# A change to a kernel

A Trainium2 kernel in raw Bass. Each change is traced through the code before it is run; then its result is given, and at the end why.

## The inputs

From the reference program:

~~~python
kernel_name = 'mk_xattn_ffn_d1_seqx_r8_8a0d96'
~~~

The reference program's inputs, by name, type and shape:

~~~text
x: float32 [16, 64, 256]
ctx_2048: float32 [16, 64, 256]
L0_xattn_gamma: float32 []
L0_ffn_w_gate: float32 [1024, 256]
L0_ffn_w_up: float32 [1024, 256]
L0_ffn_w_down: float32 [256, 1024]
L0_ffn_ln_weight: float32 [1024]
~~~

## The kernel

This version passes the check below.

~~~python
from contextlib import ExitStack
import concourse.bass as bass
from concourse import mybir
ALU = mybir.AluOpType
ACT = mybir.ActivationFunctionType
AX = mybir.AxisListType
F32 = mybir.dt.float32
BF16 = mybir.dt.bfloat16
P = 128
B, D, L = 16, 64, 256
HEADS = 8
DH = D // HEADS
ROWS = B * D
T = ROWS // P
BH = P // DH
HALF = BH // 2
HID = 1024
PARTS = 3
REP = DH * PARTS
STACK = REP * PARTS
STACK_M = STACK + PARTS
A_BANKS = 3
MBUF = 4
QT, LT, KC = L // P, L // P, L // P
IC = HID // P
NBUF = 3
LAG = 14
RING = 8
GROUP = 4
SCALE = float(DH) ** -0.5
EPS = 1e-5
RMS_EPS = 1e-6
QP = 127.0
ROUND = 12582912.0
N_W = float(HID * L)
DMA = 16
PE_CTX, PE_M, PE_OTR, PE_RET, PE_ATR = 15, 21, 64, 70, 82
PE_G0, PE_G1, PE_HTR0, PE_HTR1, PE_DOWN = 86, 88, 105, 108, 113
ACT_QK1, ACT_QK2, ACT_CTX, ACT_M, ACT_O, ACT_AQ, ACT_AT = -31, -25, 16, 20, 62, 79, 82
ACT_T0, ACT_T1, ACT_SQ, ACT_HQ, ACT_H0, ACT_H1 = 86, 87, 93, 101, 107, 108
DVE_DEN, DVE_NORM, DVE_X1, DVE_LN, DVE_AGGR, DVE_XN, DVE_AMAX = 64, 66, 69, 69, 70, 73, 73
DVE_GU0, DVE_H0, DVE_GU1, DVE_H1, DVE_HMAX, DVE_OUT = 88, 88, 89, 90, 95, 113
POOL_XHAT, POOL_QK1, POOL_QK3, POOL_M, POOL_RSTD = -29, -26, -19, 21, 71
POOL_A, POOL_HW0, POOL_HW1, POOL_CR, POOL_H = 77, 97, 100, 100, 101
SP_STORE, SP_LOAD, SP_OUT = -26, -20, 119
SP_W = (12, 13, 14, 21, 22, 23, 24, 25, 26, 27, 28, 29)
SP_LNW = 50
ACT_WS, WS_STEP, PE_W, DVE_W, POOL_WQ, DVE_WQ, WQ_STEP = 28, 5, 41, 41, 42, 44, 4
PE_WB, WB_STEP, WB_LAG = 45, 2, 0
POOL_INIT, DVE_STATS = 10, 8
BANK_CTX, BANK_M, BANK_OTR, BANK_RET, BANK_ATR, BANK_HTR0, BANK_HTR1, BANK_DOWN, BANK_W = 1, 1, 0, 0, 1, 0, 1, 0, 0
FIRST = -BH
PV_LAG = 2
PERIOD = 2 * BH
LAST = (PERIOD * (T - 1) + SP_OUT) // 2 + 2
N = BH * T
def tile_at(m, r):
    u, rest = divmod(m - r, PERIOD)
    return u if rest == 0 and 0 <= u < T else None
def half_at(m, r):
    k, rest = divmod(m - r, PERIOD // 2)
    return k if rest == 0 and 0 <= k < 2 * T else None
def unit(n):
    t, i = divmod(n, BH)
    return t, i, HALF * (i // HALF) + 2 * (i % GROUP) + (i % HALF) // GROUP
def build(nc, x, ctx_in, gamma, w_gate, w_up, w_down, ln_weight, out):
    q_scratch = nc.dram_tensor("q_scratch", (T, DH, PARTS, BH, L), BF16, kind="Internal").ap()
    k_scratch = nc.dram_tensor("k_scratch", (T, DH, PARTS, BH, L), BF16, kind="Internal").ap()
    x_rows = x.rearrange("(g b) d l -> g (b d) l", g=T)
    ctx_rows = ctx_in.rearrange("(g b) d l -> g (b d) l", g=T)
    out_rows = out.rearrange("(g b) d l -> g (b d) l", g=T)
    with ExitStack() as ctx:
        def sb(name, shape, dt=F32):
            return ctx.enter_context(nc.sbuf_tensor(name, shape, dt))
        def ps(name):
            return ctx.enter_context(nc.psum_tensor(name, [P, 512], F32))
        def sem(name):
            return ctx.enter_context(nc.semaphore(name))
        x_sb = sb("x_sb", [P, T, L])
        c_sb = sb("c_sb", [P, T, L])
        w_sb = sb("w_sb", [P, 3, HID * L // P])
        lnw = sb("lnw", [P, HID])
        gam = sb("gam", [P, 1])
        ident = sb("ident", [P, P])
        ident_b = sb("ident_b", [P, P], BF16)
        ones = sb("ones", [P, P])
        neg_half = sb("neg_half", [P, T])
        minus_one = sb("minus_one", [P, 1])
        stats = sb("stats", [P, T, 6])
        mv = sb("mv", [P, T, 2])
        rstd = sb("rstd", [P, T])
        shift = sb("shift", [P, T - 1])
        xhat = sb("xhat", [P, 2, L])
        rest = sb("rest", [P, 2, L])
        q_parts = sb("q_parts", [P, 2, PARTS, L], BF16)
        k_parts = sb("k_parts", [P, 2, PARTS, L], BF16)
        q_stack = sb("q_stack", [STACK_M, NBUF, BH, L], BF16)
        k_stack = sb("k_stack", [STACK_M, NBUF, BH, L], BF16)
        one_rows = sb("one_rows", [PARTS, L], BF16)
        mneg = sb("mneg", [P, MBUF, HALF * QT])
        mrest = sb("mrest", [P, HALF * QT])
        m_parts = sb("m_parts", [P, 2, PARTS, HALF * QT], BF16)
        mt = sb("mt", [PARTS * HALF * QT, 2, P], BF16)
        probs = sb("probs", [P, RING, LT * L])
        vt = sb("vt", [P, 2, LT, BH // 2, 2, 4 * DH])
        o_sb = sb("o_sb", [P, 2 * L])
        rden = sb("rden", [P, 2, QT, HALF])
        on = sb("on", [P, QT, 2, HALF, DH])
        x1 = sb("x1", [P, 2, L])
        stats2 = sb("stats2", [P, 6])
        mv2 = sb("mv2", [P, 2])
        rstd2 = sb("rstd2", [P, 1])
        xn = sb("xn", [P, L])
        aq = sb("aq", [P, L])
        aT = sb("aT", [P, KC, P], BF16)
        a_max = sb("a_max", [P, 1])
        a_inv = sb("a_inv", [P, 1])
        a_sig = sb("a_sig", [P, 1])
        wsum = sb("wsum", [P, 3])
        wmean = sb("wmean", [P, 3])
        winv = sb("winv", [P, 3])
        whalf = sb("whalf", [P, 1])
        tscale = sb("tscale", [P, 1])
        hscale = sb("hscale", [P, 1])
        hscale2 = sb("hscale2", [P, 1])
        hscale127 = sb("hscale127", [P, 1])
        th = sb("th", [P, 2, 512])
        gu = sb("gu", [P, 2, 512])
        h = sb("h", [P, HID])
        unused = sb("unused", [P, HID * L // P])
        hw = sb("hw", [P, HID])
        hq = sb("hq", [P, HID])
        hT = sb("hT", [P, IC, P], BF16)
        ssq = sb("ssq", [P, 2])
        hvar = sb("hvar", [P, 1])
        hrms = sb("hrms", [P, 1])
        cr = sb("cr", [P, 1])
        cr127 = sb("cr127", [P, 1])
        h_max = sb("h_max", [P, 1])
        h_inv = sb("h_inv", [P, 1])
        h_rec = sb("h_rec", [P, 1])
        h_sig = sb("h_sig", [P, 1])
        yscale = sb("yscale", [P, 1])
        y_sb = sb("y_sb", [P, 2, L])
        wgT = sb("wgT", [P, 2, KC, HID], BF16)
        wdT = sb("wdT", [P, IC, L], BF16)
        psA = [ps(f"psA{i}") for i in range(A_BANKS)]
        psB = [ps("psB0"), ps("psB1")]
        psO = ps("psO")
        psG = ps("psG")
        psU = ps("psU")
        banks = (psG, psU)
        s_x = [sem(f"x_loaded{i}") for i in range(3)]
        s_c = [sem(f"ctx_loaded{i}") for i in range(3)]
        s_w = [sem(f"w_loaded{i}") for i in range(3)]
        s_lnw = sem("lnw_loaded")
        s_rows = sem("rows_of_ones_made")
        s_ident = sem("ident_made")
        s_const = sem("const_made")
        s_vt0 = sem("vt_cleared")
        s_xvar = sem("x_variance")
        s_rstd = sem("x_rstd")
        s_xhat = sem("xhat_made")
        s_p1 = sem("first_part")
        s_r1 = sem("first_rest")
        s_p2 = sem("second_part")
        s_p3 = sem("third_part")
        s_qst = [sem(f"q_stored{i}") for i in range(2)]
        s_kst = [[sem(f"k_part{c}_stored{i}") for i in range(2)] for c in range(PARTS)]
        s_ones = [sem(f"ones_loaded{i}") for i in range(NBUF)]
        s_stack = [sem(f"stack_loaded{i}") for i in range(NBUF)]
        s_a = sem("a_scores")
        s_red = sem("row_max")
        s_ms = sem("max_split")
        s_mt = sem("max_transposed")
        s_mtsb = sem("max_rows_copied")
        s_mrow = [sem(f"max_rows_loaded{i}") for i in range(2)]
        s_b = sem("b_scores")
        s_exp = sem("exps")
        s_pv = sem("outputs_summed")
        s_ctr = sem("ctx_transposed")
        s_vt = sem("vt_ready")
        s_oev = sem("o_copied")
        s_otr = sem("o_transposed")
        s_den = sem("sums_inverted")
        s_on = sem("o_normalised")
        s_ret = sem("ret_transposed")
        s_x1 = sem("x1_made")
        s_stat2 = sem("x1_statistics")
        s_var2 = sem("x1_variance")
        s_rstd2 = sem("x1_rstd")
        s_xn = sem("x1_normalised")
        s_amax = sem("a_max_done")
        s_asig = sem("a_scale")
        s_aq = sem("a_rounded")
        s_atr = sem("a_transposed")
        s_aT = sem("aT_ready")
        s_tsc = sem("tanh_scale")
        s_g = sem("gate_done")
        s_u = sem("up_done")
        s_th = sem("tanh_done")
        s_gu = sem("gate_used")
        s_h = sem("h_done")
        s_ssq = sem("sum_of_squares")
        s_hw = sem("h_weighted")
        s_cr = sem("rms_scale")
        s_hmax = sem("h_max_done")
        s_hsig = sem("h_scale")
        s_ysc = sem("y_scale")
        s_hq = sem("h_rounded")
        s_htr = sem("h_transposed")
        s_hT = sem("hT_ready")
        s_hq_last = sem("h_rounded_dve")
        s_hT_last = sem("hT_ready_dve")
        s_y = sem("down_done")
        s_out = sem("out_made")
        s_st = [sem("out_stored0"), sem("out_stored1")]
        s_ws = sem("w_abs_sums")
        s_wt = sem("w_totals")
        s_wm = sem("w_means")
        s_wr = sem("w_rounded")
        s_wq = sem("w_limited")
        s_wtr = sem("w_transposed")
        s_wT = sem("wT_act")
        s_wTd = sem("wT_dve")
        s_dve = sem("dve_chain")
        s_pool = sem("pool_chain")
        block = ctx.enter_context(nc.Block())
        def gate_up(u, c):
            return (psA[0], psA[1]) if (u, c) == (T - 1, 1) else (psG, psU)
        WB = {PE_WB + WB_STEP * k: k for k in range(12)}
        def store(eng, t, k, c):
            src, dst, done = ((k_parts, k_scratch, s_kst[c]), (q_parts, q_scratch, s_qst))[k]
            eng.dma_start(dst[t, :, c].rearrange("d b l -> b d l"), src[:, t % 2, c, :]).then_inc(done[t % 2], DMA)
        def first_rest(eng, t, k):
            eng.wait_ge(s_p1, 2 * t + k + 1)
            eng.tensor_tensor(rest[:, k, :], (c_sb[:, t, :], xhat[:, t % 2, :])[k], (k_parts, q_parts)[k][:, t % 2, 0, :],
                              ALU.subtract).then_inc(s_r1, 1)
        def third_part(eng, t, k):
            if t >= 2:
                eng.wait_ge((s_kst[2], s_qst)[k][t % 2], (DMA, PARTS * DMA)[k] * (t // 2))
            eng.wait_ge(s_p2, 2 * t + k + 1)
            part = (k_parts, q_parts)[k]
            eng.tensor_tensor(part[:, t % 2, 2, :], rest[:, k, :], part[:, t % 2, 1, :], ALU.subtract).then_inc(s_p3, 1)
        def weigh(eng, u, c):
            eng.wait_ge(s_h, 2 * u + c + 1)
            if u:
                eng.wait_ge(s_hq, u)
            else:
                eng.wait_ge(s_lnw, 2 * DMA)
            half = slice(c * 512, (c + 1) * 512)
            eng.tensor_tensor(hw[:, half], h[:, half], lnw[:, half], ALU.mult).then_inc(s_hw, 1)
        def load_k(eng, t):
            for c in range(PARTS):
                eng.wait_ge(s_kst[c][t % 2], DMA * (t // 2 + 1))
                row = k_scratch[t, :, c].rearrange("d b l -> d (b l)")
                eng.dma_start(k_stack[REP * c:REP * (c + 1), t % NBUF].rearrange("p b l -> p (b l)"),
                              row.unsqueeze(1).to_broadcast([DH, PARTS, BH * L])).then_inc(s_stack[t % NBUF], DMA)
        def load_q(eng, t):
            eng.wait_ge(s_qst[t % 2], PARTS * DMA * (t // 2 + 1))
            rows = q_scratch[t].rearrange("d c b l -> (d c) (b l)")
            for c in range(PARTS):
                eng.dma_start(q_stack[REP * c:REP * (c + 1), t % NBUF].rearrange("p b l -> p (b l)"),
                              rows).then_inc(s_stack[t % NBUF], DMA)
        def load_ones(eng, t):
            eng.dma_start(k_stack[STACK:STACK_M, t],
                          one_rows[:, :].unsqueeze(1).to_broadcast([PARTS, BH, L])).then_inc(s_ones[t], DMA)
        @block.sync
        def _(sp):
            def load_w(k, j):
                wide = w_sb[:, k, :].rearrange("p (c n) -> p c n", c=4)
                if k < 2:
                    rows = (w_gate, w_up)[k].rearrange("(j c p) n -> j p c n", c=2, p=P)[j]
                    sp.dma_start(wide[:, j, :].rearrange("p (c n) -> p c n", c=2), rows).then_inc(s_w[k], DMA)
                else:
                    half = slice(512 * (j % 2), 512 * (j % 2 + 1))
                    sp.dma_start(wide[:, j, :], w_down[P * (j // 2):P * (j // 2 + 1), half]).then_inc(s_w[k], DMA)
            for t in range(2):
                sp.dma_start(c_sb[:, t, :], ctx_rows[t]).then_inc(s_c[t], DMA)
                sp.dma_start(x_sb[:, t, :], x_rows[t]).then_inc(s_x[t], DMA)
            for c in range(PARTS):
                sp.wait_ge((s_p1, s_p2, s_p3)[c], 2)
                store(sp, 0, 1, c)
            load_q(sp, 0)
            sp.wait_ge(s_rows, 1)
            load_ones(sp, 0)
            for m in range(2 * FIRST, 2 * LAST):
                t = tile_at(m, SP_STORE)
                if t:
                    for c in range(PARTS):
                        for k in range(2):
                            sp.wait_ge((s_p1, s_p2, s_p3)[c], 2 * t + k + 1)
                            store(sp, t, k, c)
                t = tile_at(m, SP_LOAD)
                if t:
                    if t >= NBUF:
                        sp.wait_ge(s_b, BH * (t - NBUF + 1))
                    load_k(sp, t)
                    load_q(sp, t)
                    if t < NBUF:
                        load_ones(sp, t)
                if m in SP_W:
                    load_w(*divmod(SP_W.index(m), 4))
                if m == SP_LNW:
                    sp.dma_start(lnw[:, :], ln_weight.partition_broadcast(P)).then_inc(s_lnw, DMA)
                    sp.dma_start(gam[:, :], gamma.partition_broadcast(P)).then_inc(s_lnw, DMA)
                k = half_at(m, ACT_M)
                if k is not None:
                    t, half = divmod(k, 2)
                    sp.wait_ge(s_mtsb, k + 1)
                    sp.dma_start(q_stack[STACK:STACK_M, t % NBUF, half * HALF:(half + 1) * HALF, :]
                                 .rearrange("c b (q l) -> c (b q) l", q=QT), mt[:, k % 2, :]).then_inc(s_mrow[half], DMA)
                u = tile_at(m, SP_OUT)
                if u is not None:
                    sp.wait_ge(s_out, u + 1)
                    sp.dma_start(out_rows[u], y_sb[:, u % 2, :]).then_inc(s_st[u % 2], DMA)
            for i in range(2):
                sp.wait_ge(s_st[i], DMA * (T // 2))
        @block.tensor
        def _(pe):
            read = {}
            def take(bank, reader, count):
                if bank in read:
                    pe.wait_ge(*read[bank])
                read[bank] = (reader, count)
            def keep_clock(count):
                for _ in range(count):
                    pe.matmul(psB[0][:, :], aT[:, 0, :], wgT[:, 0, 0, 0:512], start=True, stop=True)
            pe.wait_ge(s_ident, 2)
            for m in range(2 * FIRST, 2 * LAST):
                n, after = divmod(m, 2)
                if not after and 0 <= n < N:
                    t, i, bh = unit(n)
                    if i == 0:
                        pe.wait_ge(s_stack[t % NBUF], 2 * PARTS * DMA * (t // NBUF + 1))
                    if n >= A_BANKS:
                        pe.wait_ge(s_red, n - A_BANKS + 1)
                    for qt in range(QT):
                        mm = pe.matmul(psA[n % A_BANKS][:, qt * L:(qt + 1) * L],
                                       q_stack[0:STACK, t % NBUF, bh, qt * P:(qt + 1) * P],
                                       k_stack[0:STACK, t % NBUF, bh, :], start=True, stop=True)
                    mm.then_inc(s_a, 1)
                b = n - LAG
                if after and 0 <= b < N:
                    t, i, bh = unit(b)
                    if i % HALF == 0:
                        pe.wait_ge(s_mrow[i // HALF], DMA * (t + 1))
                    if b < NBUF * BH and i == 0:
                        pe.wait_ge(s_ones[t], DMA)
                    if b >= 2:
                        pe.wait_ge(s_exp, b - 1)
                    for lt in range(LT):
                        mm = pe.matmul(psB[b % 2][:, lt * L:(lt + 1) * L],
                                       k_stack[:, t % NBUF, bh, lt * P:(lt + 1) * P],
                                       q_stack[:, t % NBUF, bh, :], start=True, stop=True)
                    mm.then_inc(s_b, 1)
                g = (n - LAG - PV_LAG) // GROUP
                if after and (n - LAG - PV_LAG) % GROUP == GROUP - 1 and 0 <= g < N // GROUP:
                    t, i = divmod(g, BH // GROUP)
                    half, par = divmod(i, 2)
                    pe.wait_ge(s_exp, GROUP * (g + 1))
                    if i == 0:
                        pe.wait_ge(s_vt, 2 * (t + 1))
                        if t:
                            pe.wait_ge(s_oev, t)
                    for lt in range(LT):
                        for j in range(GROUP):
                            mm = pe.matmul(psO[32 * j:32 * (j + 1), half * L:(half + 1) * L],
                                           vt[:, t % 2, lt, half * GROUP + j, par, :],
                                           probs[:, (GROUP * g + j) % RING, lt * L:(lt + 1) * L],
                                           start=(par == 0 and lt == 0), stop=(par == 1 and lt == LT - 1))
                    mm.then_inc(s_pv, 1)
                t = tile_at(m, PE_CTX)
                if t is not None:
                    take(BANK_CTX, s_vt, 2 * (t + 1))
                    pe.wait_ge(s_c[min(t, 2)], DMA)
                    for lt in range(LT):
                        mm = pe.transpose(banks[BANK_CTX][:, lt * P:(lt + 1) * P], c_sb[:, t, lt * P:(lt + 1) * P], ident[:, :])
                    mm.then_inc(s_ctr, 1)
                k = half_at(m, PE_M)
                if k is not None:
                    take(BANK_M, s_mtsb, k + 1)
                    pe.wait_ge(s_ms, k + 1)
                    pe.transpose(banks[BANK_M][0:PARTS * HALF * QT, 0:P // 2].bitcast(BF16),
                                 m_parts[:, k % 2].rearrange("p c n -> p (c n)"), ident_b[:, :]).then_inc(s_mt, 1)
                if m == PE_W:
                    take(BANK_W, s_wm, 1)
                    pe.wait_ge(s_ws, 3)
                    pe.matmul(banks[BANK_W][:, 0:3], ones[:, :], wsum[:, :], start=True, stop=True).then_inc(s_wt, 1)
                if m in WB:
                    k = WB[m]
                    bank = banks[k % 2]
                    take(k % 2, (s_wT, s_wTd)[k % 2], k // 2 + 1)
                    w, r = divmod(k, 4)
                    pe.wait_ge(s_wq, w + 1)
                    for j in range(4):
                        if w < 2:
                            cc, kc = divmod(r, 2)
                            src = w_sb[:, w, (4 * cc + j) * L + kc * P:(4 * cc + j) * L + (kc + 1) * P]
                        else:
                            ic, hc = 2 * r + j // 2, j % 2
                            src = w_sb[:, w, hc * HID + ic * P:hc * HID + (ic + 1) * P]
                        mm = pe.transpose(bank[:, j * P:(j + 1) * P], src, ident[:, :])
                    mm.then_inc(s_wtr, 1)
                u = tile_at(m, PE_OTR)
                if u is not None:
                    take(BANK_OTR, s_on, 2 * (u + 1))
                    pe.wait_ge(s_oev, u + 1)
                    for k in range(4):
                        mm = pe.transpose(banks[BANK_OTR][:, k * P:(k + 1) * P], o_sb[:, k * P:(k + 1) * P], ident[:, :])
                    mm.then_inc(s_otr, 1)
                u = tile_at(m, PE_RET)
                if u is not None:
                    take(BANK_RET, s_x1, u + 1)
                    pe.wait_ge(s_on, 2 * (u + 1))
                    for qt in range(QT):
                        mm = pe.transpose(banks[BANK_RET][:, qt * P:(qt + 1) * P],
                                          on[:, qt].rearrange("p a b d -> p (a b d)"), ident[:, :])
                    mm.then_inc(s_ret, 1)
                u = tile_at(m, PE_ATR)
                if u is not None:
                    take(BANK_ATR, s_aT, u + 1)
                    pe.wait_ge(s_aq, u + 1)
                    for kc in range(KC):
                        mm = pe.transpose(banks[BANK_ATR][:, kc * P:(kc + 1) * P], aq[:, kc * P:(kc + 1) * P], ident[:, :])
                    mm.then_inc(s_atr, 1)
                for c, r in ((0, PE_G0), (1, PE_G1)):
                    u = tile_at(m, r)
                    if u is not None:
                        if c == 0:
                            pe.wait_ge(s_aT, u + 1)
                            pe.wait_ge(s_wT, 6)
                            pe.wait_ge(s_wTd, 6)
                        if (u, c) == (T - 1, 1):
                            pe.wait_ge(s_red, N)
                        for w, bank, done, reader in ((0, gate_up(u, c)[0], s_g, s_gu), (1, gate_up(u, c)[1], s_u, s_h)):
                            if (u, c) != (T - 1, 1):
                                take(w, reader, 2 * u + c + 1)
                            for kc in range(KC):
                                mm = pe.matmul(bank[:, :], aT[:, kc, :], wgT[:, w, kc, c * 512:(c + 1) * 512],
                                               start=(kc == 0), stop=(kc == KC - 1))
                            mm.then_inc(done, 1)
                        if (u, c) == (T - 1, 1):
                            keep_clock(4)
                            pe.wait_ge(s_h, 2 * T - 1)
                            keep_clock(4)
                            pe.wait_ge(s_h, 2 * T)
                            keep_clock(6)
                            pe.wait_ge(s_hmax, T)
                            keep_clock(2)
                for c, r in ((0, PE_HTR0), (1, PE_HTR1)):
                    u = tile_at(m, r)
                    if u is not None:
                        last = (u, c) == (T - 1, 0)
                        pe.wait_ge(*((s_hq, u + 1) if not last else (s_hq_last, 1)))
                        bank = banks[(BANK_HTR0, BANK_HTR1)[c]]
                        take((BANK_HTR0, BANK_HTR1)[c], *((s_hT, min(2 * u + c + 1, 2 * T - 1)) if not last else (s_hT_last, 1)))
                        for j in range(4):
                            ic = 4 * c + j
                            mm = pe.transpose(bank[:, j * P:(j + 1) * P], hq[:, ic * P:(ic + 1) * P], ident[:, :])
                        mm.then_inc(s_htr, 1)
                u = tile_at(m, PE_DOWN)
                if u is not None:
                    take(BANK_DOWN, s_out, u + 1)
                    for ic in range(IC):
                        if ic == 0 and u == T - 1:
                            pe.wait_ge(s_hT_last, 1)
                        elif ic % (IC // 2) == 0:
                            pe.wait_ge(s_hT, min(2 * u + ic // 4 + 1, 2 * T - 1))
                        mm = pe.matmul(banks[BANK_DOWN][:, 0:L], hT[:, ic, :], wdT[:, ic, :], start=(ic == 0), stop=(ic == IC - 1))
                    mm.then_inc(s_y, 1)
        @block.scalar
        def _(act):
            act.wait_ge(s_c[0], DMA)
            act.activation(k_parts[:, 0, 0, :], c_sb[:, 0, :], ACT.Copy).then_inc(s_p1, 1)
            act.wait_ge(s_p1, 1)
            store(act, 0, 0, 0)
            act.wait_ge(s_r1, 1)
            act.activation(k_parts[:, 0, 1, :], rest[:, 0, :], ACT.Copy).then_inc(s_p2, 1)
            act.wait_ge(s_p2, 1)
            store(act, 0, 0, 1)
            act.wait_ge(s_xhat, 1)
            act.activation(q_parts[:, 0, 0, :], xhat[:, 0, :], ACT.Copy).then_inc(s_p1, 1)
            act.wait_ge(s_p3, 1)
            store(act, 0, 0, 2)
            act.wait_ge(s_r1, 2)
            act.activation(q_parts[:, 0, 1, :], rest[:, 1, :], ACT.Copy).then_inc(s_p2, 1)
            act.wait_ge(s_p3, 2)
            load_k(act, 0)
            act.dma_start(x_sb[:, 2:T, :], x_rows[2:T].rearrange("g p l -> p g l")).then_inc(s_x[2], DMA)
            act.dma_start(c_sb[:, 2:T, :], ctx_rows[2:T].rearrange("g p l -> p g l")).then_inc(s_c[2], DMA)
            for m in range(2 * FIRST, 2 * LAST):
                n, after = divmod(m, 2)
                b = n - LAG
                if after and 0 <= b < N:
                    act.wait_ge(s_b, b + 1)
                    if b >= RING:
                        act.wait_ge(s_pv, (b - RING) // GROUP + 1)
                    act.activation(probs[:, b % RING, :], psB[b % 2][:, :], ACT.Exp, scale=SCALE).then_inc(s_exp, 1)
                t = tile_at(m, ACT_QK1)
                if t:
                    if t >= 2:
                        act.wait_ge(s_kst[0][t % 2], DMA * (t // 2))
                        act.wait_ge(s_qst[t % 2], PARTS * DMA * (t // 2))
                    act.wait_ge(s_c[min(t, 2)], DMA)
                    act.activation(k_parts[:, t % 2, 0, :], c_sb[:, t, :], ACT.Copy).then_inc(s_p1, 1)
                    act.wait_ge(s_xhat, t + 1)
                    act.activation(q_parts[:, t % 2, 0, :], xhat[:, t % 2, :], ACT.Copy).then_inc(s_p1, 1)
                t = tile_at(m, ACT_QK2)
                if t:
                    if t >= 2:
                        act.wait_ge(s_kst[1][t % 2], DMA * (t // 2))
                    for k in range(2):
                        act.wait_ge(s_r1, 2 * t + k + 1)
                        act.activation((k_parts, q_parts)[k][:, t % 2, 1, :], rest[:, k, :], ACT.Copy).then_inc(s_p2, 1)
                k, off = divmod(m - ACT_WS, WS_STEP)
                if off == 0 and 0 <= k < 3:
                    act.wait_ge(s_w[k], 4 * DMA)
                    act.activation(unused[:, :], w_sb[:, k, :], ACT.Abs,
                                   accum_out=wsum[:, k:k + 1]).then_inc(s_ws, 1)
                    act.wait_ge(s_ws, k + 1)
                k = half_at(m, ACT_M)
                if k is not None:
                    act.wait_ge(s_mt, k + 1)
                    if k >= 2:
                        act.wait_ge(s_mrow[k % 2], DMA * (k // 2))
                    act.activation(mt[:, k % 2, :], banks[BANK_M][0:PARTS * HALF * QT, 0:P // 2].bitcast(BF16),
                                   ACT.Copy).then_inc(s_mtsb, 1)
                u = tile_at(m, ACT_O)
                if u is not None:
                    act.wait_ge(s_pv, (BH // GROUP) * (u + 1))
                    if u:
                        act.wait_ge(s_otr, u)
                    act.activation(o_sb[:, :], psO[:, :], ACT.Copy).then_inc(s_oev, 1)
                if m - WB_LAG in WB and WB[m - WB_LAG] % 2 == 0:
                    k = WB[m - WB_LAG]
                    act.wait_ge(s_wtr, k + 1)
                    w, r = divmod(k, 4)
                    cc, kc = divmod(r, 2)
                    dst = wgT[:, w, kc, 512 * cc:512 * (cc + 1)] if w < 2 else wdT[:, 2 * r:2 * r + 2, :].rearrange("p a b -> p (a b)")
                    act.activation(dst, psG[:, :], ACT.Identity, bias=-ROUND).then_inc(s_wT, 1)
                u = tile_at(m, ACT_AQ)
                if u is not None:
                    act.wait_ge(s_asig, u + 1)
                    if u:
                        act.wait_ge(s_atr, u)
                    act.activation(aq[:, :], xn[:, :], ACT.Identity, bias=ROUND, scale=a_sig[:, 0:1]).then_inc(s_aq, 1)
                u = tile_at(m, ACT_AT)
                if u is not None:
                    act.wait_ge(s_atr, u + 1)
                    if u:
                        act.wait_ge(s_u, 2 * u)
                    act.activation(aT[:, :, :].rearrange("p a b -> p (a b)"), banks[BANK_ATR][:, 0:KC * P], ACT.Identity,
                                   bias=-ROUND).then_inc(s_aT, 1)
                for c, r in ((0, ACT_T0), (1, ACT_T1)):
                    u = tile_at(m, r)
                    if u is not None:
                        act.wait_ge(s_g, 2 * u + c + 1)
                        act.wait_ge(s_tsc, u + 1)
                        if u:
                            act.wait_ge(s_gu, 2 * u + c - 1)
                        act.activation(th[:, c, :], gate_up(u, c)[0][:, :], ACT.Tanh, scale=tscale[:, 0:1]).then_inc(s_th, 1)
                u = tile_at(m, ACT_SQ)
                if u is not None:
                    if u:
                        act.wait_ge(s_cr, u)
                    if u < T - 1:
                        act.wait_ge(s_h, 2 * u + 2)
                        act.activation(unused[:, 0:HID], h[:, :], ACT.Square, accum_out=ssq[:, 0:1]).then_inc(s_ssq, 1)
                    else:
                        for c in range(2):
                            act.wait_ge(s_h, 2 * u + c + 1)
                            act.activation(unused[:, c * 512:(c + 1) * 512], h[:, c * 512:(c + 1) * 512], ACT.Square,
                                           accum_out=ssq[:, c:c + 1]).then_inc(s_ssq, 1)
                u = tile_at(m, ACT_HQ)
                if u is not None:
                    act.wait_ge(s_hsig, u + 1)
                    if u:
                        act.wait_ge(s_htr, 2 * u)
                    first = 0 if u < T - 1 else HID // 2
                    act.activation(hq[:, first:HID], hw[:, first:HID], ACT.Identity, bias=ROUND,
                                   scale=h_sig[:, 0:1]).then_inc(s_hq, 1)
                for c, r, bank in ((0, ACT_H0, banks[BANK_HTR0]), (1, ACT_H1, banks[BANK_HTR1])):
                    u = tile_at(m, r)
                    if u is not None and (u, c) != (T - 1, 0):
                        act.wait_ge(s_htr, 2 * u + c + 1)
                        if u:
                            act.wait_ge(s_y, u)
                        act.activation(hT[:, 4 * c:4 * c + 4, :].rearrange("p a b -> p (a b)"), bank[:, :],
                                       ACT.Identity, bias=-ROUND).then_inc(s_hT, 1)
                t = tile_at(m, ACT_CTX)
                if t is not None:
                    act.wait_ge(s_ctr, t + 1)
                    act.wait_ge(s_vt0, 4)
                    if t >= 2:
                        act.wait_ge(s_pv, (BH // GROUP) * (t - 1))
                    src = banks[BANK_CTX][:, 0:LT * P].rearrange("p (a b i d) -> p a b i d", a=LT, i=2, d=DH)
                    for i in range(2):
                        act.activation(vt[:, t % 2, :, :, i, 2 * DH * i:2 * DH * i + DH], src[:, :, :, i, :],
                                       ACT.Copy).then_inc(s_vt, 1)
        @block.vector
        def _(dve):
            links = [0]
            def link(ins):
                links[0] += 1
                ins.then_inc(s_dve, 1)
                dve.wait_ge(s_dve, links[0])
            dve.wait_ge(s_x[0], DMA)
            link(dve.bn_stats(stats[:, 0, :], x_sb[:, 0, :]))
            dve.bn_aggr(mv[:, 0, :], stats[:, 0, :]).then_inc(s_xvar, 1)
            first_rest(dve, 0, 0)
            dve.wait_ge(s_rstd, 1)
            dve.tensor_scalar(xhat[:, 0, :], x_sb[:, 0, :], mv[:, 0, 0:1], rstd[:, 0:1],
                              ALU.subtract, ALU.mult).then_inc(s_xhat, 1)
            third_part(dve, 0, 0)
            dve.wait_ge(s_xhat, 1)
            first_rest(dve, 0, 1)
            third_part(dve, 0, 1)
            for m in range(2 * FIRST, 2 * LAST):
                n, after = divmod(m, 2)
                if m in (2 * FIRST, DVE_STATS):
                    tiles = range(1, 2) if m == 2 * FIRST else range(2, T)
                    dve.wait_ge(s_x[tiles[0]], DMA)
                    for t in tiles:
                        st = dve.bn_stats(stats[:, t, :], x_sb[:, t, :])
                    link(st)
                    for t in tiles:
                        st = dve.bn_aggr(mv[:, t, :], stats[:, t, :])
                    st.then_inc(s_xvar, 1)
                if after and 0 <= n < N:
                    k = n // HALF
                    if n % HALF == 0 and k >= MBUF:
                        dve.wait_ge(s_ms, k - MBUF + 1)
                    bh = unit(n)[2]
                    dve.wait_ge(s_a, n + 1)
                    dve.tensor_reduce(mneg[:, k % MBUF, QT * (bh % HALF):QT * (bh % HALF + 1)],
                                      psA[n % A_BANKS][:, :].rearrange("p (q l) -> p q l", q=QT), AX.X, ALU.max,
                                      negate=True).then_inc(s_red, 1)
                if m == DVE_W:
                    dve.wait_ge(s_wt, 1)
                    link(dve.tensor_scalar(wmean[:, :], banks[BANK_W][:, 0:3], 1.0 / N_W, EPS, ALU.mult, ALU.max))
                    link(dve.reciprocal(winv[:, :], wmean[:, :]))
                    dve.tensor_scalar(whalf[:, :], wmean[:, 0:1], 0.5, None, ALU.mult).then_inc(s_wm, 1)
                k, off = divmod(m - DVE_WQ, WQ_STEP)
                if off == 0 and 0 <= k < 3:
                    dve.wait_ge(s_wr, k + 1)
                    dve.tensor_scalar(w_sb[:, k, :], w_sb[:, k, :], ROUND - 1.0, ROUND + 1.0, ALU.max,
                                      ALU.min).then_inc(s_wq, 1)
                if m - WB_LAG in WB and WB[m - WB_LAG] % 2 == 1:
                    k = WB[m - WB_LAG]
                    w, r = divmod(k, 4)
                    cc, kc = divmod(r, 2)
                    dst = wgT[:, w, kc, 512 * cc:512 * (cc + 1)] if w < 2 else wdT[:, 2 * r:2 * r + 2, :].rearrange("p a b -> p (a b)")
                    dve.wait_ge(s_wtr, k + 1)
                    dve.tensor_scalar(dst, psU[:, :], ROUND, None, ALU.subtract).then_inc(s_wTd, 1)
                u = tile_at(m, DVE_DEN)
                if u is not None:
                    dve.wait_ge(s_otr, u + 1)
                    o = banks[BANK_OTR][:, :].rearrange("p (a q b d) -> p a q b d", a=2, q=QT, d=2 * DH)
                    if u:
                        dve.wait_ge(s_on, 2 * u)
                    dve.reciprocal(rden[:, :, :, :], o[:, :, :, :, DH]).then_inc(s_den, 1)
                u = tile_at(m, DVE_NORM)
                if u is not None:
                    dve.wait_ge(s_den, u + 1)
                    if u:
                        dve.wait_ge(s_ret, u)
                    o = banks[BANK_OTR][:, :].rearrange("p (a q b d) -> p a q b d", a=2, q=QT, d=2 * DH)
                    for a in range(2):
                        dve.tensor_tensor(on[:, :, a], o[:, a, :, :, 0:DH],
                                          rden[:, a].unsqueeze(3).to_broadcast([P, QT, HALF, DH]),
                                          ALU.mult).then_inc(s_on, 1)
                u = tile_at(m, DVE_X1)
                if u is not None:
                    dve.wait_ge(s_ret, u + 1)
                    if u == 0:
                        dve.wait_ge(s_lnw, 2 * DMA)
                    dve.scalar_tensor_tensor(out=x1[:, u % 2, :], in0=banks[BANK_RET][:, 0:L], scalar=gam[:, 0:1],
                                             in1=x_sb[:, u, :], op0=ALU.mult, op1=ALU.add).then_inc(s_x1, 1)
                u = tile_at(m, DVE_LN)
                if u is not None:
                    dve.wait_ge(s_x1, u + 1)
                    if u:
                        dve.wait_ge(s_var2, u)
                    dve.bn_stats(stats2[:, :], x1[:, u % 2, :]).then_inc(s_stat2, 1)
                u = tile_at(m, DVE_AGGR)
                if u is not None:
                    dve.wait_ge(s_stat2, u + 1)
                    if u:
                        dve.wait_ge(s_xn, u)
                    dve.bn_aggr(mv2[:, :], stats2[:, :]).then_inc(s_var2, 1)
                u = tile_at(m, DVE_XN)
                if u is not None:
                    dve.wait_ge(s_rstd2, u + 1)
                    if u:
                        dve.wait_ge(s_aq, u)
                    dve.tensor_scalar(xn[:, :], x1[:, u % 2, :], mv2[:, 0:1], rstd2[:, 0:1], ALU.subtract,
                                      ALU.mult).then_inc(s_xn, 1)
                u = tile_at(m, DVE_AMAX)
                if u is not None:
                    dve.wait_ge(s_xn, u + 1)
                    if u:
                        dve.wait_ge(s_asig, u)
                    dve.tensor_reduce(a_max[:, :], xn[:, :], AX.X, ALU.max,
                                      apply_absolute_value=True).then_inc(s_amax, 1)
                    if u == T - 1:
                        dve.wait_ge(s_amax, u + 1)
                        link(dve.tensor_scalar(a_inv[:, :], a_max[:, :], EPS, 1.0 / QP, ALU.max, ALU.mult))
                        dve.wait_ge(s_aq, u)
                        dve.reciprocal(a_sig[:, :], a_inv[:, :]).then_inc(s_asig, 1)
                for c, r in ((0, DVE_GU0), (1, DVE_GU1)):
                    u = tile_at(m, r)
                    if u is not None:
                        dve.wait_ge(s_th, 2 * u + c + 1)
                        dve.scalar_tensor_tensor(out=gu[:, c, :], in0=th[:, c, :], scalar=1.0,
                                                 in1=gate_up(u, c)[0][:, :],
                                                 op0=ALU.add, op1=ALU.mult).then_inc(s_gu, 1)
                for c, r in ((0, DVE_H0), (1, DVE_H1)):
                    u = tile_at(m, r)
                    if u is not None:
                        dve.wait_ge(s_gu, 2 * u + c + 1)
                        dve.wait_ge(s_u, 2 * u + c + 1)
                        if u:
                            dve.wait_ge(s_ssq, u)
                            dve.wait_ge(s_hw, 2 * u)
                        dve.tensor_tensor(h[:, c * 512:(c + 1) * 512], gate_up(u, c)[1][:, :], gu[:, c, :], ALU.mult).then_inc(s_h, 1)
                u = tile_at(m, DVE_HMAX)
                if u is not None:
                    if u == T - 1:
                        weigh(dve, u, 1)
                    dve.wait_ge(s_hw, 2 * u + 2)
                    if u:
                        dve.wait_ge(s_hsig, u)
                    dve.tensor_reduce(h_max[:, :], hw[:, :], AX.X, ALU.max, apply_absolute_value=True).then_inc(s_hmax, 1)
                    if u == T - 1:
                        dve.wait_ge(s_hmax, u + 1)
                        dve.wait_ge(s_cr, u + 1)
                        link(dve.tensor_scalar(h_inv[:, :], h_max[:, :], cr127[:, 0:1], EPS / QP, ALU.mult, ALU.max))
                        link(dve.reciprocal(h_rec[:, :], h_inv[:, :]))
                        dve.wait_ge(s_hq, u)
                        dve.wait_ge(s_out, u)
                        dve.tensor_tensor(h_sig[:, :], h_rec[:, :], cr[:, :], ALU.mult).then_inc(s_hsig, 1)
                        dve.tensor_tensor(yscale[:, :], h_inv[:, :], wmean[:, 2:3], ALU.mult).then_inc(s_ysc, 1)
                        dve.wait_ge(s_hsig, u + 1)
                        dve.wait_ge(s_htr, 2 * u)
                        dve.tensor_scalar(hq[:, 0:HID // 2], hw[:, 0:HID // 2], h_sig[:, 0:1], ROUND, ALU.mult,
                                          ALU.add).then_inc(s_hq_last, 1)
                        dve.wait_ge(s_htr, 2 * T - 1)
                        dve.wait_ge(s_y, u)
                        dve.tensor_scalar(hT[:, 0:IC // 2, :].rearrange("p a b -> p (a b)"), banks[BANK_HTR0][:, :],
                                          ROUND, None, ALU.subtract).then_inc(s_hT_last, 1)
                u = tile_at(m, DVE_OUT)
                if u is not None:
                    dve.wait_ge(s_y, u + 1)
                    dve.wait_ge(s_ysc, u + 1)
                    if u >= 2:
                        dve.wait_ge(s_st[u % 2], DMA * (u // 2))
                    dve.scalar_tensor_tensor(out=y_sb[:, u % 2, :], in0=banks[BANK_DOWN][:, 0:L], scalar=yscale[:, 0:1],
                                             in1=x1[:, u % 2, :], op0=ALU.mult, op1=ALU.add).then_inc(s_out, 1)
        @block.gpsimd
        def _(pool):
            links = [0]
            def link(ins):
                links[0] += 1
                ins.then_inc(s_pool, 1)
                pool.wait_ge(s_pool, links[0])
            pool.memset(neg_half[:, :], -0.5).then_inc(s_const, 1)
            pool.memset(minus_one[:, :], -1.0).then_inc(s_const, 1)
            link(pool.memset(ident[:, :], 0.0))
            pool.affine_select(out=ident[:, :], in_=ident[:, :], compare_op=ALU.not_equal, fill=1.0, base=0,
                               pattern=[[-1, P]], channel_multiplier=1).then_inc(s_ident, 1)
            pool.wait_ge(s_ident, 1)
            pool.tensor_copy(ident_b[:, :], ident[:, :]).then_inc(s_ident, 1)
            pool.memset(one_rows[:, :], 1.0).then_inc(s_rows, 1)
            pool.memset(ones[:, :], 1.0).then_inc(s_const, 1)
            pool.wait_ge(s_const, 3)
            pool.wait_ge(s_xvar, 1)
            link(pool.tensor_scalar(rstd[:, 0:1], mv[:, 0, 1:2], 1.0, EPS, ALU.mult, ALU.add))
            pool.tensor_tensor(rstd[:, 0:1], rstd[:, 0:1], neg_half[:, 0:1], ALU.pow).then_inc(s_rstd, 1)
            def rstd_of(a, b):
                link(pool.tensor_scalar(rstd[:, a:b], mv[:, a:b, 1], 1.0, EPS, ALU.mult, ALU.add))
                link(pool.tensor_tensor(rstd[:, a:b], rstd[:, a:b], neg_half[:, a:b], ALU.pow))
                link(pool.tensor_tensor(shift[:, a - 1:b - 1], mv[:, a:b, 0], rstd[:, a:b], ALU.mult))
                link(pool.tensor_scalar(shift[:, a - 1:b - 1], shift[:, a - 1:b - 1], -1.0, 0.0, ALU.mult, ALU.add))
            pool.wait_ge(s_xvar, 2)
            rstd_of(1, 2)
            link(pool.memset(vt[:, :, :, :, :, :], 0.0))
            for i in range(2):
                for b in range(2):
                    pool.memset(vt[:, b, :, :, i, 2 * DH * i + DH:2 * DH * i + DH + 1], 1.0).then_inc(s_vt0, 1)
            for m in range(2 * FIRST, 2 * LAST):
                n, after = divmod(m, 2)
                t = tile_at(m, POOL_XHAT)
                if t:
                    if t >= 2:
                        pool.wait_ge(s_p1, 2 * t - 2)
                    pool.tensor_scalar(xhat[:, t % 2, :], x_sb[:, t, :], rstd[:, t:t + 1], shift[:, t - 1:t],
                                       ALU.mult, ALU.add).then_inc(s_xhat, 1)
                    pool.wait_ge(s_xhat, t + 1)
                t = tile_at(m, POOL_QK1)
                if t:
                    for k in range(2):
                        if t == 1:
                            pool.wait_ge(s_p3, k + 1)
                        first_rest(pool, t, k)
                t = tile_at(m, POOL_QK3)
                if t:
                    for k in range(2):
                        third_part(pool, t, k)
                if m == POOL_INIT:
                    pool.wait_ge(s_xvar, 3)
                    rstd_of(2, T)
                k, off = divmod(m - POOL_WQ, WQ_STEP)
                if off == 0 and 0 <= k < 3:
                    if k == 0:
                        pool.wait_ge(s_wm, 1)
                    pool.tensor_scalar(w_sb[:, k, :], w_sb[:, k, :], winv[:, k:k + 1], ROUND, ALU.mult,
                                       ALU.add).then_inc(s_wr, 1)
                k = half_at(m, POOL_M)
                if k is not None:
                    pool.wait_ge(s_red, HALF * (k + 1))
                    if k >= 2:
                        pool.wait_ge(s_mt, k - 1)
                    worst, part = mneg[:, k % MBUF, :], m_parts[:, k % 2]
                    link(pool.tensor_copy(part[:, 0, :], worst))
                    link(pool.tensor_tensor(mrest[:, :], worst, part[:, 0, :], ALU.subtract))
                    link(pool.tensor_copy(part[:, 1, :], mrest[:, :]))
                    pool.tensor_tensor(part[:, 2, :], mrest[:, :], part[:, 1, :], ALU.subtract).then_inc(s_ms, 1)
                u = tile_at(m, POOL_RSTD)
                if u is not None:
                    pool.wait_ge(s_var2, u + 1)
                    link(pool.tensor_scalar(rstd2[:, :], mv2[:, 1:2], 1.0, EPS, ALU.mult, ALU.add))
                    pool.tensor_tensor(rstd2[:, :], rstd2[:, :], neg_half[:, 0:1], ALU.pow).then_inc(s_rstd2, 1)
                u = tile_at(m, POOL_A)
                if u is not None:
                    if u < T - 1:
                        pool.wait_ge(s_amax, u + 1)
                        link(pool.tensor_scalar(a_inv[:, :], a_max[:, :], EPS, 1.0 / QP, ALU.max, ALU.mult))
                        if u:
                            pool.wait_ge(s_aq, u)
                        else:
                            pool.wait_ge(s_wm, 1)
                        pool.tensor_tensor(a_sig[:, :], a_inv[:, :], minus_one[:, 0:1], ALU.pow).then_inc(s_asig, 1)
                    else:
                        pool.wait_ge(s_asig, T)
                    if u:
                        pool.wait_ge(s_th, 2 * u)
                    pool.tensor_tensor(tscale[:, :], a_inv[:, :], whalf[:, :], ALU.mult).then_inc(s_tsc, 1)
                    link(pool.tensor_tensor(hscale2[:, :], a_inv[:, :], wmean[:, 1:2], ALU.mult))
                    pool.wait_ge(s_tsc, u + 1)
                    link(pool.tensor_tensor(hscale[:, :], tscale[:, :], hscale2[:, :], ALU.mult))
                    link(pool.tensor_scalar(hscale127[:, :], hscale[:, :], 1.0 / QP, 0.0, ALU.mult, ALU.add))
                    link(pool.tensor_tensor(hscale2[:, :], hscale[:, :], hscale[:, :], ALU.mult))
                    link(pool.tensor_scalar(hscale2[:, :], hscale2[:, :], 1.0 / HID, 0.0, ALU.mult, ALU.add))
                for c, r in ((0, POOL_HW0), (1, POOL_HW1)):
                    u = tile_at(m, r)
                    if u is not None and 2 * u + c < 2 * T - 1:
                        weigh(pool, u, c)
                u = tile_at(m, POOL_CR)
                if u is not None:
                    pool.wait_ge(s_ssq, u + 1)
                    link(pool.tensor_scalar(hvar[:, :], ssq[:, 0:1], hscale2[:, 0:1], RMS_EPS, ALU.mult, ALU.add))
                    if u == T - 1:
                        pool.wait_ge(s_ssq, T + 1)
                        link(pool.tensor_scalar(hvar[:, :], ssq[:, 1:2], hscale2[:, 0:1], hvar[:, 0:1], ALU.mult, ALU.add))
                    link(pool.tensor_tensor(hrms[:, :], hvar[:, :], neg_half[:, 0:1], ALU.pow))
                    link(pool.tensor_tensor(cr127[:, :], hrms[:, :], hscale127[:, :], ALU.mult))
                    pool.tensor_tensor(cr[:, :], hrms[:, :], hscale[:, :], ALU.mult).then_inc(s_cr, 1)
                u = tile_at(m, POOL_H)
                if u is not None and u < T - 1:
                    pool.wait_ge(s_hmax, u + 1)
                    pool.wait_ge(s_cr, u + 1)
                    link(pool.tensor_scalar(h_inv[:, :], h_max[:, :], cr127[:, 0:1], EPS / QP, ALU.mult, ALU.max))
                    link(pool.tensor_tensor(h_rec[:, :], h_inv[:, :], minus_one[:, 0:1], ALU.pow))
                    if u:
                        pool.wait_ge(s_hq, u)
                        pool.wait_ge(s_out, u)
                    pool.tensor_tensor(h_sig[:, :], h_rec[:, :], cr[:, :], ALU.mult).then_inc(s_hsig, 1)
                    pool.tensor_tensor(yscale[:, :], h_inv[:, :], wmean[:, 2:3], ALU.mult).then_inc(s_ysc, 1)
_INS = ["x", "ctx_2048", "L0_xattn_gamma", "L0_ffn_w_gate", "L0_ffn_w_up", "L0_ffn_w_down", "L0_ffn_ln_weight"]
def kernel(**inputs):
    import numpy as _np
    import concourse.bacc as _bacc
    from concourse import mybir as _mybir
    from concourse.bass_utils import run_bass_kernel_spmd as _run
    nc = _bacc.Bacc("TRN2", target_bir_lowering=False, num_devices=1)
    arrays, args = {}, []
    for name in _INS:
        a = _np.ascontiguousarray(inputs[name])
        arrays[f"in_{name}_dram"] = a
        args.append(nc.dram_tensor(f"in_{name}_dram", a.shape, _mybir.dt.from_np(a.dtype), kind="ExternalInput").ap())
    args.append(nc.dram_tensor("out_0_dram", (B, D, L), F32, kind="ExternalOutput").ap())
    build(nc, *args)
    r = _run(nc, [arrays], core_ids=[0])
    return r.results[0]["out_0_dram"]
~~~

## The check

Each version is built for the chip and then run in the instruction-level simulator with its race detector on. The run must end, and the outputs must be finite and agree with the reference within bounds. A version can fail by a data race, a semaphore race, a deadlock, NaN or inf, wrong values, a read of memory that it has not written, or a refusal by the build. The simulator fills memory that was never written with NaN and refuses most reads of bytes that still belong to an earlier tile. The race detector takes semaphore waits and drains, with what follows from them, as order. Queue order serves between TensorE's matmuls and transposes, except in the row-tile case below; on another engine it does not order a compute instruction's write after an earlier compute instruction's read, whatever the distance. It also counts as data races, when nothing orders them, two engines on one PSUM bank and 32-partition quadrant, reads included; two matmuls from different row tiles of one tiling mode into one bank and quadrant; and two Pool instructions in which different Q7 cores both read or both write the same 16 partitions, the cores being counted from each operand's start partition. A wait on an engine's compute instruction covers its earlier compute instructions. Most reads of SBUF or PSUM bytes last written under another tensor's name are refused, padding included.

## Change 1, to the kernel above

~~~diff
--- before.py
+++ after.py
@@ -45,8 +45,8 @@
 SP_STORE, SP_LOAD, SP_OUT = -26, -20, 119
 SP_W = (12, 13, 14, 21, 22, 23, 24, 25, 26, 27, 28, 29)
 SP_LNW = 50
-ACT_WS, WS_STEP, PE_W, DVE_W, POOL_WQ, DVE_WQ, WQ_STEP = 28, 5, 41, 41, 42, 44, 4
-PE_WB, WB_STEP, WB_LAG = 45, 2, 0
+ACT_WS, WS_STEP, PE_W, DVE_W, POOL_WQ, DVE_WQ, WQ_STEP = 40, 4, 51, 51, 52, 54, 5
+PE_WB, WB_STEP, WB_LAG = 56, 2, 1
 POOL_INIT, DVE_STATS = 10, 8
 BANK_CTX, BANK_M, BANK_OTR, BANK_RET, BANK_ATR, BANK_HTR0, BANK_HTR1, BANK_DOWN, BANK_W = 1, 1, 0, 0, 1, 0, 1, 0, 0
 FIRST = -BH
~~~

### Trace

1. The hunks.
- Line 1 moves the weight statistics: ACT_WS 28→40, WS_STEP 5→4, PE_W and DVE_W 41→51, POOL_WQ 42→52, DVE_WQ 44→54, WQ_STEP 4→5. It touches `w_sb`, `wsum`, `wmean`, bank 0 (`psG`), `s_ws`, `s_wt`, `s_wm`, `s_wr`, `s_wq`.
- Line 2 moves the weight transposes: PE_WB 45→56, step 2 kept, WB_LAG 0→1. It touches banks 0 and 1, `s_wtr`, `s_wT`, `s_wTd`, `wgT`, `wdT`.

2. Constants: BH = 16, HALF = 8, T = 8, PERIOD = 32. `WB` is now {56:0, 58:1, 60:2, 62:3, 64:4, 66:5, ..., 78:11}. Drains use `m - WB_LAG in WB`, so Scalar handles k = 0, 2, 4 at m = 57, 61, 65 and Vector handles k = 1, 3, 5 at 59, 63, 67. Transposes now sit on even m and drains on odd m.

3. Are the statistics ordered? Scalar sums at m = 40, 44, 48, each behind `act.wait_ge(s_w[k], 4 * DMA)`; SP issues those loads by m = 29. PE at 51 waits `s_ws` 3. Vector at 51 waits `s_wt` 1 and posts `s_wm`. Pool at 52 waits `s_wm` before overwriting `w_sb`, so the sums have been read by then. Closed by `pool.wait_ge(s_wm, 1)`.

4. Does rounding keep up? Pool handles k = 0, 1, 2 at 52, 57, 62, and Vector clamps at 54, 59, 64 behind `s_wr`. PE needs `s_wq` 1, 2, 3 at m = 56, 64, 72. Each clamp has an earlier m and waits only on Pool at an earlier m. That closes.

5. Bank 1 on the first trips: CTX at 47 is drained at Scalar 48. M at 53 takes `s_vt` 4 and is read by `s_mtsb` 3, which Scalar posts from its slot at 52. That slot waits for PE 53. PE's B at 53 is b = 12 and needs `s_exp` 11, whose exp b = 10 came at Scalar 49, so PE reaches 53 unaided. At 58, k = 1 takes bank 1 on `s_mtsb` 3, which is satisfied.

6. Bank 0 on the first trips: at 56, k = 0 waits `s_wm` 1. Scalar drains it at 57 after exp b = 14, which needs `s_b` 15 from PE 57. PE has nothing blocking on `s_wT` 1 until k = 2 at 60, so it reaches 57. At 60, k = 2 is written; its drain at Scalar 61 follows exp b = 16, needing `s_b` 17 from PE 61, again reachable. At 64, k = 4 waits `s_wT` 2, from Scalar 61. Good so far.

7. What follows k = 4 within the same PE iteration? `tile_at(64, PE_OTR)` is 0, so after the WB block PE runs `take(BANK_OTR, s_on, 2 * (u + 1))` on bank 0. The dictionary entry is now (`s_wT`, 4 // 2 + 1 = 3). PE therefore waits at m = 64 for `s_wT` ≥ 3.

8. Who posts the third `s_wT`? Only Scalar's k = 4 drain, at m = 65. Within that iteration the exp block stands first: n = 32, after = 1, b = 32 - 14 = 18, with `act.wait_ge(s_b, b + 1)` = 19.

9. How far is `s_b`? PE issues B on odd m only. At m = 63, n = 31 and b = 17, so `s_b` is 18. Score b = 18 belongs to PE m = 65, behind the blocked wait at 64. Scalar waits for PE 65, and PE at 64 waits for Scalar 65.

10. Can Scalar's drain get ahead of the exp? The Trainium skill says each engine has its own instruction stream and that ScalarE's queue is strict FIFO, so the semaphore wait for exp holds back the drain. No other instruction increments `s_wT` or `s_b`. With the old values the last bank-0 transpose before OTR was k = 8 at 61, drained at Scalar 61 behind `s_b` 17 from PE 61; there the cycle did not exist.

11. Is something else met before it? Scalar's ACT_O at 62 waits `s_pv` 4, given by g = 3 at PE 63; that PE step needs `s_exp` 16, and exp b = 15 came at Scalar 59. So both engines do arrive at the cycle. The drains read their banks after `s_wtr`, and each later bank write waits for its drain, so no unordered access appears in the moved prefix.

12. Forecast: the run stops with PE at 64 holding for `s_wT` 3 and Scalar at 65 holding for `s_b` 19. This cycle follows from program order on every schedule and precedes any output store.

Verdict before the run: it deadlocks (chance of passing: 2 in 100).

### Result

The version deadlocked.

~~~text
DeadlockException: Deadlock detected!
simulate(): machine quiescent with 10 timeline(s) still parked — deadlock:
  Core 0: PE waits for ACT, ACT waits for PE.
  Core 0: PE is stuck at I-538 (EventSemaphore, just before kernel.py:410): wT_act (Sem189) is 2 and must be >= 3. ACT I-2106 (Activation, kernel.py:541) would add 1, but comes 5 instructions after I-2097, where ACT is stuck; 3 more instructions would add to it.
  Core 0: ACT is stuck at I-2097 (EventSemaphore, just before kernel.py:499): b_scores (Sem142) is 18 and must be >= 19. PE I-545 (Matmult, kernel.py:353) would add 1, but comes 6 instructions after I-538, where PE is stuck; 109 more instructions would add to it.
  Core 0: DVE is stuck at I-2894 (Reciprocal, kernel.py:662): o_transposed (Sem148) is 0 and must be >= 1. PE I-542 (Matmult, kernel.py:410) would add 1, but comes 4 instructions after I-538, where PE is stuck; 7 more instructions would add to it.
  Core 0: SP is stuck at I-135 (DMACopy, kernel.py:311): max_rows_copied (Sem139) is 3 and must be >= 4. ACT I-2112 (Activation, kernel.py:527) would add 1, but comes 9 instructions after I-2097, where ACT is stuck; 12 more instructions would add to it.
  Core 0: P
~~~

## Trying a fix

Step 7 already found the PE side, and steps 8 and 9 close the cycle: PE at I-538 holds for `wT_act` 3, now 2, and ACT at I-2097 holds for `b_scores` 19, now 18. The changed `PE_WB, WB_STEP, WB_LAG` line sets it off. The same slip would recur at m = 70 if only k = 4 were moved to 62: k = 8 would meet `PE_RET`. Starting at 55 clears both.

~~~diff
--- before.py
+++ after.py
@@ -47,5 +47,5 @@
 SP_LNW = 50
 ACT_WS, WS_STEP, PE_W, DVE_W, POOL_WQ, DVE_WQ, WQ_STEP = 40, 4, 51, 51, 52, 54, 5
-PE_WB, WB_STEP, WB_LAG = 56, 2, 1
+PE_WB, WB_STEP, WB_LAG = 55, 2, 1
 POOL_INIT, DVE_STATS = 10, 8
 BANK_CTX, BANK_M, BANK_OTR, BANK_RET, BANK_ATR, BANK_HTR0, BANK_HTR1, BANK_DOWN, BANK_W = 1, 1, 0, 0, 1, 0, 1, 0, 0
~~~

Bank-0 transposes fall at 55, 59, 63, 67, 71, 75, and Scalar drains them one slot later, on even m without an exp. OTR at 64 needs the drain at 64, whose preceding exp needs only PE 63; RET at 70 needs the drain at 68. The new risk is k = 7 sharing m = 69 with M: it waits for `s_mtsb` 4, but M is issued first and Scalar 68 can copy it. `s_wq` is posted at 54, 59, 64, before its uses. Chance of passing: 92 in 100.

The patched version passed the check.

The pass shows that the build accepts the patch and that the check finds neither the deadlock nor a race; it does not test the patched version on a chip. The patch cures the fault: each Scalar drain that OTR or RET awaits now comes before the exp that needs the tensor engine's next score. The moved statistics and `WB_LAG` 1 stay; the transposes give up one slot of their delay. The printed code shows no other place to mend. The try's remark on m = 70 is false as worded: moving k = 4 alone to 62 would leave k = 8 at 72. It holds when the whole sequence starts at 54, which puts k = 4 at 62 and k = 8 at 70.

## Why change 1 failed

A drain of a bank may follow, on its own engine, only waits that can be satisfied before the tensor engine passes its next `take` of that bank. The rule comes from the semaphore waits and program order. Before the change, k = 8 at 61 was the last bank-0 transpose before OTR, and its drain needed no later score. A chip would hang too: the Trainium skill on PSUM calls ScalarE's queue strict FIFO.

The trace in hindsight. The forecast was right, and steps 7 to 9 decided it. Step 10's "No other instruction increments `s_wT` or `s_b`" is false: the drains for k = 6, 8 and 10 also add to `s_wT` (the message's 3 more), and 109 further score matmuls add to `s_b`. All lie behind the blocked pair, so the cycle stands. The failing run settles step 11's question of whether both engines arrive there.

To carry over. When a change delays a bank's drain by a slot, check whether the writer waits for that drain, at its next use of the bank, while the drain now follows, on its own engine, a wait that only a later instruction of the writer can satisfy.
